# A change to a kernel

A Trainium2 kernel in raw Bass. Each change is traced through the code before it is run; then its result is given, and at the end why.

## The inputs

From the reference program:

~~~python
kernel_name = 'mk_vit_tower_d2_tok_img256_r4_281842'
~~~

The reference program's inputs, by name, type and shape:

~~~text
x: float32 [16, 64, 128, 64]
L0_tok_W: float32 [64, 1152]
L0_attn_qkv_w: float32 [192, 64]
L0_attn_qkv_b: float32 [192]
L0_attn_proj_w: float32 [64, 64]
L0_attn_proj_b: float32 [64]
L0_attn_bias_table: float32 [104]
L0_ffn_route_id: int32 [64]
L0_ffn_Wi: float32 [128, 64]
L0_ffn_bi: float32 [128]
L0_ffn_Wr: float32 [2, 16, 128, 128]
L0_ffn_br: float32 [2, 16, 128]
L0_ffn_Ws: float32 [2, 1, 128, 128]
L0_ffn_bs: float32 [2, 1, 128]
L0_ffn_Wo: float32 [64, 128]
L0_ffn_bo: float32 [64]
L1_attn_qkv_w: float32 [192, 64]
L1_attn_proj_w: float32 [64, 64]
L1_attn_proj_b: float32 [64]
L1_ffn_Wg: float32 [64, 8]
L1_ffn_bg: float32 [8]
L1_ffn_W1: float32 [8, 64, 128]
L1_ffn_b1: float32 [8, 128]
L1_ffn_W2: float32 [8, 128, 64]
L1_ffn_b2: float32 [8, 64]
~~~

## The kernel

This version passes the check below. Parts that the changes do not touch are left out, as marked.

~~~python
from contextlib import ExitStack
import concourse.bass as bass
from concourse import mybir
F32 = mybir.dt.float32
BF16 = mybir.dt.bfloat16
I32 = mybir.dt.int32
ALU = mybir.AluOpType
ACT = mybir.ActivationFunctionType
AX = mybir.AxisListType
B, C, T, V_LEN = 16, 64, 128, 64
N_TOK = 1024
P = 128
JT = N_TOK // P
H, HD = 8, 8
HID = 128
E = 8
G = 4
EPS = 1e-5
PARTS = 3
PROD = PARTS * PARTS * HD
WINDOW = 7
K_MAX = 96
K_NAT = 96
K_ALL = K_MAX + PARTS
UNITS = 16
HEAD_GROUPS = [(0, 1, 2, 3, 4, 5, 6, 7)]
ROWS_H = 0
HEADS = 4
SUPER = 32
SUPERS = 4
N_ACC = SUPERS // 2
LEAD = 14
TURN = 5
RING_USES = SUPER + 1
TILES = 8
ATTN = SUPERS * SUPER
DMA_QK = (PARTS + 1) * PARTS * 16
DMA_MAX = HEADS * 16
N_TILES = 2 * B * ATTN
FAR = 2.0 ** 100
SIDE_BANKS = {
    "TOKA": ((1,), (0,)), "TOKB": ((0,),), "TOKC": ((0,),), "TR": ((0,),), "QK": ((0, 1),), "QV": ((0, 1),),
    "CT": ((0,), (1,)), "OTR": ((0,),), "PROJ": ((0, 1),), "H1": ((0, 1),), "L0": ((0,), (1,)),
    "L1": ((0,), (1,)), "WO": ((0,),), "GATE": ((0, 1),), "MT": ((0,),), "OUT": ((0,),), "FY0": ((1,),),
}
class Lin:
    def __init__(self, k, c):
        self.k, self.c = k, c
    def __add__(self, n):
        return Lin(self.k + n.k, self.c + n.c) if isinstance(n, Lin) else Lin(self.k, self.c + n)
    __radd__ = __add__
    def __sub__(self, n):
        return self + (-n)
    def __mul__(self, n):
        return Lin(self.k * n, self.c * n)
    __rmul__ = __mul__
def side_parts(stages):
    for name, b, *more in stages:
        n = {"RL": 4 * PARTS, "SCR": 1 + PARTS}.get(name, max(len(SIDE_BANKS.get(name, ())), 1))
        for k in range(n):
            yield (name, b, k, k == n - 1, *more)
def buffer_of(a, b):
    if isinstance(b, int):
        if (a, b) == (0, 0):
            return 1
        if (a, b) == (1, B - 1):
            return 0
    return a
def loads_before(a, b):
    if isinstance(b, int):
        if (a, b) == (0, 0):
            return 0
        if (a, b) == (1, B - 1):
            return b
    return b - 1 if a == 0 else b + 1
def tiles_before_free(a, b):
    if a == 0:
        return 0 if isinstance(b, int) and b == 0 else (2 * b - 2) * ATTN
    return 2 * b * ATTN if isinstance(b, int) and b == B - 1 else (2 * b + 1) * ATTN
def side_schedule(r, f1, f2, f3, first=False, last=False):
    at = {n: [] for n in range(2 * ATTN)}
    def put(n, name, b, *more, every=2):
        for k, part in enumerate(side_parts([(name, b, *more)])):
            at[n + every * k].append(part)
    def middle_of(b, n):
        for dn, name, *more in ((0, "CT"), (5, "OTR"), (8, "PROJ", 0), (11, "LN1", "a"),
                                (17, "LN2", "a"), (18, "BO"), (25, "TR", "a"), (28, "H1"), (32, "L0"),
                                (38, "L1"), (44, "WO"), (47, "LN1", "1"), (53, "LN2", "1"),
                                (61, "TR", "1"), (64, "QK", 1), (68, "QV", 1)):
            put(n + dn, name, b, *more)
    def short_middle_of(b, n):
        for dn, name, *more in ((0, "CT"), (4, "OTR"), (6, "PROJ", 0), (8, "LN1", "a"),
                                (12, "LN2", "a"), (12, "BO"), (18, "TR", "a"), (20, "H1"), (22, "L0"),
                                (26, "L1"), (30, "WO"), (32, "LN1", "1"), (36, "LN2", "1"),
                                (42, "TR", "1"), (44, "QK", 1), (46, "QV", 1), (54, "SCR", 1),
                                (54, "VC", 1), (58, "RL", 1)):
            put(n + dn, name, b, *more, every=0 if name in ("SCR", "RL") else 2)
    if first:
        put(0, "ZK", 1)
        short_middle_of(r, 4)
        put(72, "HO0", r + 1)
    else:
        put(2, "SCR", r, 1)
        put(3, "VC", r, 1)
        put(16, "RL", r, 1)
    if f2:
        put(4, "LX", r + 2, 0)
    if f1:
        put(4, "CT", r - 1)
        put(10, "OTR", r - 1)
        put(13, "PROJ", r - 1, 1)
        put(16, "LN1", r - 1, "m")
        put(22, "LN2", r - 1, "m")
        put(30, "TR", r - 1, "m")
        put(33, "GATE", r - 1)
        put(40, "RANK", r - 1)
        put(44, "MT", r - 1)
        put(48, "FW", r - 1)
        for k in range(E + 1):
            put(51 + 3 * k, f"FY{k}", r - 1)
        put(82, "OUT", r - 1)
    if f2:
        put(78, "TOKA", r + 2)
        put(83, "LX", r + 2, 1)
        put(97, "TOKB", r + 2)
        put(102, "TOKC", r + 2)
        put(105, "LN1", r + 2, "0")
        put(111, "LN2", r + 2, "0")
        put(119, "TR", r + 2, "0")
        put(122, "QK", r + 2, 0)
        put(126, "QV", r + 2, 0)
        put(131, "VC", r + 2, 0)
        put(135, "SCR", r + 2, 0)
        put(144, "RL", r + 2, 0)
        put(232, "HO0", r + 2)
    if f3:
        put(96, "WCL", r + 1)
        put(120, "WCA", r + 1)
        if last:
            put(130, "ZK", 0)
            short_middle_of(r + 1, 135)
        else:
            middle_of(r + 1, 133)
    put(150, "HO1", r)
    for parts in at.values():
        banks = [bk for x in parts if x[0] in SIDE_BANKS for bk in SIDE_BANKS[x[0]][x[2]]]
        assert len(banks) == len(set(banks)), parts
    return at
def program_phases():
    start = [("TOKA", 0), ("TOKB", 0), ("TOKC", 0), ("LN1", 0, "0"), ("LN2", 0, "0"), ("TR", 0, "0"),
             ("QK", 0, 0), ("QV", 0, 0), ("LX", 1, 0), ("TOKA", 1), ("SCR", 0, 0), ("VC", 0, 0), ("LX", 1, 1),
             ("RL", 0, 0), ("HO0", 0), ("TOKB", 1), ("TOKC", 1), ("LN1", 1, "0"), ("LN2", 1, "0")]
    first = {n: [] for n in range(ATTN)}
    for n, *stages in ((2, ("TR", 1, "0")), (5, ("QK", 1, 0)), (9, ("QV", 1, 0)),
                       (13, ("VC", 1, 0)), (14, ("SCR", 1, 0)), (26, ("RL", 1, 0)), (56, ("WCL", 0)),
                       (80, ("WCA", 0))):
        for k, part in enumerate(side_parts(stages)):
            first[n + 2 * k].append(part)
    ending = side_schedule(B - 1, True, False, False)
    last = {n: [] for n in range(ATTN)}
    end = []
    for n in sorted(ending):
        for x in ending[n]:
            if x[0] in ("SCR", "VC", "RL"):
                continue
            if n < ATTN:
                last[n].append(x)
            else:
                end.append(x)
    f1 = side_schedule(B, True, False, False)
    end += [x for n in sorted(f1) for x in f1[n] if x[0] not in ("SCR", "VC", "RL", "HO1")]
    return [
        ("serial", None, 0, list(side_parts(start))),
        ("first", None, 0, first),
        ("pair", 0, ATTN, side_schedule(0, False, True, True, first=True)),
        ("pair", 1, 3 * ATTN, side_schedule(1, True, True, True)),
        *(("pair", r, ATTN + 2 * ATTN * r, side_schedule(r, True, True, True)) for r in range(2, B - 2)),
        ("pair", B - 2, ATTN + 2 * ATTN * (B - 2), side_schedule(B - 2, True, False, True, last=True)),
        ("last", None, ATTN * (2 * B - 1), last),
        ("serial", None, 0, end),
    ]
LOOP_FROM, LOOP_TO = 2, B - 2
def side_counts(side, before):
    found, now = {}, dict(before)
    steps = side if isinstance(side, dict) else {0: side}
    for s in sorted(steps):
        for n, (name, _, k, is_last, *_) in enumerate(steps[s]):
            found[s, n] = dict(now)
            if is_last:
                now[name] = now.get(name, 0) + 1
            if name in SIDE_BANKS:
                for bk in SIDE_BANKS[name][k]:
                    now[f"bank{bk}"] = now.get(f"bank{bk}", 0) + 1
    return found, now
NAMES = ["LX", "TOKA", "TOKB", "TOKC", "LN1", "LN2", "TR", "QK", "QV", "SCR", "VC", "RL", "HO0", "HO1",
         "CT", "OTR", "ZK", "PROJ", "BO", "H1", "L0", "L1", "WO", "GATE", "RANK", "MT", "OUT", "WCL", "WCA",
         "bank0", "bank1", "FW"] + [f"FY{k}" for k in range(E + 1)]
def counted_phases():
    now, out = dict.fromkeys(NAMES, 0), []
    for phase in program_phases():
# ... lines 201 to 206 left out
        else:
            found, now = side_counts(side, now)
        out.append((*phase, found))
    return out
def super_of(kind, it, q):
    n = q // SUPERS
    if kind == "first":
        a, b = 0, n
    elif kind == "last":
# ... lines 216 to 220 left out
    else:
        a, b = (1, B - 1) if isinstance(it, int) and it == B - 2 else (0, it + 2)
    return a, b, q % 2, q % SUPERS // 2
def before_phase(kind, it):
    if kind == "first":
        return None
    if kind == "last":
        return 1, B - 2
    return (0, 0) if isinstance(it, int) and it == 0 else (1, it - 1)
def tower_kernel(nc, x, w_dft, dft, const, onehot, qk_w, v_w, pw, qk_scale, wi, routed, shared, wo, bo,
                 table, route, wg, w1, b2, w2, out):
    with ExitStack() as ctx:
        def sb(name, shape, dt=F32):
            return ctx.enter_context(nc.sbuf_tensor(name, shape, dt))
        def bank(name):
            return ctx.enter_context(nc.psum_tensor(name, [P, 512], F32))
        def sem(name):
            return ctx.enter_context(nc.semaphore(name))
        QA = [sb(f"q_rows{a}", [K_ALL, H, N_TOK], BF16) for a in (0, 1)]
        KA = [sb(f"k_rows{a}", [K_ALL, H, N_TOK], BF16) for a in (0, 1)]
        VZ = [sb(f"v_padded{a}", [P, JT, H, 32]) for a in (0, 1)]
        prob = sb("prob", [P, TILES, 512])
        mx = sb("tile_max", [P, 2, HEADS, 4, 2])
        neg_max = sb("neg_max", [P, 2, HEADS, 4])
        mres = sb("max_residue", [P, 2, HEADS, 4])
        mpart = sb("max_parts", [P, 2, HEADS, PARTS, 4], BF16)
        mrow = sb("max_rows", [PARTS * 4 * HEADS, 2, P], BF16)
        acc_sb = sb("acc_sb", [P, N_TOK])
        xt = sb("x_rows", [P, 8, 256])
# ... lines 250 to 253 left out
        XT = sb("ln_rows", [P, 512])
        Vn = sb("v_natural", [P, JT, 64])
        rec = sb("reciprocals", [P, 2, 4, H])
        OT = sb("attn_or_mask_rows", [P, 512])
        MTf = OT
        WC = sb("group_weights", [P, G, 2, HID + 1])
        WS = sb("shared_weights", [P, 2, HID + 1])
        HE = sb("hidden", [P, E, N_TOK])
        AB, QF = HE[:, 4, :], HE[:, 5, :]
        PT = HE[:, 6:8, :].rearrange("p e n -> p (e n)").bitcast(BF16)[:, 0:PARTS * N_TOK]\
            .rearrange("p (i n) -> p i n", i=PARTS)
        yacc = sb("y_sum", [P, 512])
        gs = sb("gate_scores", [P, JT, E])
# ... lines 267 to 270 left out
        CT = sb("const", [P, P + 200])
# ... lines 272 to 278 left out
        WQK = [sb(f"w_qk{a}", [P, P]) for a in (0, 1)]
        WV = [sb(f"w_v{a}", [P, 64]) for a in (0, 1)]
        WP = [sb(f"w_proj{a}", [P, 64]) for a in (0, 1)]
# ... lines 282 to 288 left out
        MS = sb("mask_far", [P, E, HID], BF16)
        WI = sb("w_in", [P, HID])
        WO = sb("w_out", [P, 64])
        bob = sb("b_out", [P, 64])
        WG = sb("w_gate", [P, E])
# ... lines 294 to 299 left out
        scr = [nc.dram_tensor(f"q_scratch{a}", (PARTS, 64, N_TOK), BF16, kind="Internal").ap()
               for a in (0, 1)]
        scr_k = [nc.dram_tensor(f"k_scratch{a}", (H, PARTS, HD, N_TOK), BF16, kind="Internal").ap()
                 for a in (0, 1)]
        NAT = [bank("nat0"), bank("nat1"), bank("nat2")]
        ST = [bank("st0"), bank("st1")]
        ACC = bank("acc")
        SIDE = [bank("side0"), bank("side1")]
        s_dft = sem("dft_in")
        s_rows = [sem("onehot_rows0"), sem("onehot_rows1")]
        s_rest, s_late = sem("late_weights"), sem("late_shared")
        s_dma, s_dve, s_pool, s_pe, s_act = (sem(n) for n in
                                             ("set_dma", "set_dve", "set_pool", "set_pe", "set_act"))
        nat_ready, nat_free, negm_ready = sem("nat_ready"), sem("nat_free"), sem("negm_ready")
        mchain, parts_ready, keys_clear = sem("mchain"), sem("parts_ready"), sem("keys_clear")
        maxrow_in = [sem("maxrow_in0"), sem("maxrow_in1")]
        st_ready, exp_done, pv_done = sem("st_ready"), sem("exp_done"), sem("pv_done")
        acc_free = sem("acc_free")
        side_full = [sem("side_full0"), sem("side_full1")]
        side_free = [sem("side_free0"), sem("side_free1")]
        x_in, x_used, edge_in, ab_ready = sem("x_in"), sem("x_used"), sem("edge_in"), sem("ab_ready")
        h0n_ready, h1n_ready, ho0, ho1 = sem("h0n_ready"), sem("h1n_ready"), sem("ho0"), sem("ho1")
        ln_d, ln_p, xt_ready, xt_used = sem("ln_d"), sem("ln_p"), sem("xt_ready"), sem("xt_used")
        qk_act, split_p, vn_ready, vc_done = sem("qk_act"), sem("split_p"), sem("vn_ready"), sem("vc_done")
        scr_out = sem("scr_out")
        qk_in = [sem("qk_in0"), sem("qk_in1")]
        tail_d, hres, rec_ready = sem("tail_d"), sem("hres"), sem("rec_ready")
        bo_done, hid_ready, wc_in, wc_ready = sem("bo_done"), sem("hid_ready"), sem("wc_in"), sem("wc_ready")
        gate_d, gate_p, mt_ready = sem("gate_d"), sem("gate_p"), sem("mt_ready")
        fw_ready, he_ready, y_ready, ot_ready = (sem(n) for n in
                                                 ("fw_ready", "he_ready", "y_ready", "ot_ready"))
        out_ready, out_dma = sem("out_ready"), sem("out_dma")
        sp_passed, pe_passed, pool_passed = sem("sp_passed"), sem("pe_passed"), sem("pool_passed")
        PHASES = counted_phases()
        block = ctx.enter_context(nc.Block())
        def counter(reg):
            def at(n):
                if isinstance(n, Lin):
                    if n.k:
                        assert n.k * LOOP_FROM + n.c > 0 and n.k > 0, (n.k, n.c)
                        return reg[0] * n.k + n.c
                    n = n.c
                return max(n, 0)
            return at
        def run_phases(eng, reg, body):
            for kind, it, n0, side, found in PHASES:
                if kind == "loop":
                    with eng.Fori(LOOP_FROM, LOOP_TO) as r:
                        reg[0] = r
                        body("pair", it, n0, side, found)
                else:
                    body(kind, it, n0, side, found)
        def over(n, d):
            return Lin(n.k // d, n.c // d) if isinstance(n, Lin) else n // d
        def n_tiles(kind):
            return 2 * ATTN if kind == "pair" else ATTN
        def vc_index(a, b):
            if a == 1:
                return 2 * b + 3 if isinstance(b, Lin) or b < B - 1 else 2 * b + 2
            return 2 * b if isinstance(b, Lin) or b > 0 else 1
        HALVES = (slice(0, 64), slice(64, P))
        ON = sq
        N_SET = {}
# ... lines 363 to 367 left out
        SET_DVE, SET_POOL, SET_PE, SET_ACT = 13, 8, 2, 0
        SET_WF, SET_BIAS, LATE = 3, 9, 8
        @block.sync
        def _(eng):
            reg = [None]
            at = counter(reg)
            def alone(_):
                eng.sem_inc(sp_passed, 1)
            def load(dst, src, done=s_dma):
                eng.dma_start(dst, src).then_inc(done, 16)
                N_SET[done] = N_SET.get(done, 0) + 16
            def load_x(b, half):
                item = x[b if isinstance(b, int) else reg[0] * b.k + b.c]
                for hh in range(2):
                    eng.dma_start((x_first if (b, half) == (0, 1) else xt)[64 * hh:64 * hh + 64, :, :],
                                  item.rearrange("c (m h j) v -> c m h (j v)", h=2, j=4)
                                  [:, 8 * half:8 * half + 8, hh]).then_inc(x_in, 16)
                if half == 0:
                    for hh in range(2):
                        eng.dma_start(xe[64 * hh:64 * hh + 64, :], item[:, T - 1, :]).then_inc(edge_in, 16)
# ... lines 388 to 391 left out
            load_x(0, 1)
            twice = (slice(0, 64), slice(64, P))
            load(CT[:, 0:P], const[:, 0:P])
            load(CT[:, P:P + 200], const[:, 4 * P:4 * P + 200])
# ... lines 396 to 420 left out
            def onehot_rows(a):
                for i in range(PARTS):
                    row = PROD + WINDOW * i
                    load(QA[a][row:row + WINDOW, :, :],
                         hot[0:WINDOW, :].unsqueeze(1).to_broadcast([WINDOW, H, N_TOK]), s_rows[a])
                    load(KA[a][row:row + WINDOW, :, :],
                         bias_parts[:, i, :].unsqueeze(1).to_broadcast([WINDOW, H, N_TOK]), s_rows[a])
            def late_loads():
                for half in twice:
                    load(B2[half.start + E:half.start + 2 * E, :], b2[0:E], s_rest)
                    for a in (0, 1):
                        for c in range(HEADS):
                            for g in range(2):
                                row, head = half.start + HD * (2 * c + g), HD * (HEADS * g + c)
                                load(WP[a][row:row + HD, :], pw[a, head:head + HD], s_rest)
                for e in range(E):
                    load(b1[:, e:e + 1], w1[64, e].unsqueeze(1), s_rest)
                load(routes[:, :], route.unsqueeze(0), s_rest)
            eng.wait_ge(s_dve, SET_BIAS)
            eng.wait_ge(s_pool, SET_POOL)
            onehot_rows(1)
            def max_dma(kind, it, n0, q, last=False):
                a, b, g, half = super_of(kind, it, q)
                v0 = over(n0, SUPER)
                turn = RING_USES * (v0 + q + 1) + (0 if last else TURN)
                alone(eng.wait_ge(nat_free, at(turn + 1)))
                for hh in range(HEADS):
                    eng.dma_start(QA[buffer_of(a, b)][K_MAX:K_ALL, HEADS * g + hh, half * 512:half * 512 + 512],
                                  mrow[4 * PARTS * hh:4 * PARTS * hh + 4 * PARTS, q % 2, :])\
                        .then_inc(maxrow_in[q % 2], 16)
            def side_stage(stage, n, tile=0):
                name, b, k, _, *more = stage
                if name in ("RL", "SCR") and tile:
                    alone(eng.wait_ge(st_ready, tile))
                if name == "LX":
                    half = more[0]
                    alone(eng.wait_ge(x_used, at(2 * b + half)))
                    load_x(b, half)
                elif name == "SCR":
                    u = buffer_of(more[0], b)
                    if k == 0:
                        alone(eng.wait_ge(split_p, at(4 * (n["SCR"] + 1))))
                        alone(eng.wait_ge(qk_in[u], at(DMA_QK * loads_before(more[0], b))))
                        eng.dma_start(scr[u].rearrange("i p n -> p i n"), PT[0:64, :, :]).then_inc(scr_out, 16)
                    else:
                        eng.dma_start(scr_k[u][:, k - 1], PT[64:P, k - 1, :]).then_inc(scr_out, 16)
                elif name == "RL":
                    a = more[0]
                    u = buffer_of(a, b)
                    if k == 0:
                        alone(eng.wait_ge(scr_out, at(16 * (1 + PARTS) * (n["RL"] + 1))))
                        alone(eng.wait_ge(st_ready, at(tiles_before_free(a, b))))
                        if a == 1 and b in (0, B - 1):
                            alone(eng.wait_ge(keys_clear, 1 if b == 0 else 2))
                    i, j = k // (PARTS + 1), k % (PARTS + 1)
                    if j < PARTS:
                        row = PARTS * HD * i + HD * j
                        eng.dma_start(QA[u][row:row + HD, :, :],
                                      scr[u][i, 0:64, :].rearrange("(h d) n -> d h n", d=HD))\
                            .then_inc(qk_in[u], 16)
                    else:
                        eng.dma_start(KA[u][PARTS * HD * i:PARTS * HD * (i + 1), :, :],
                                      scr_k[u].rearrange("h j d n -> (j d) h n")).then_inc(qk_in[u], 16)
                elif name == "WCL":
                    if b == 0:
                        eng.wait_ge(s_rest, N_SET[s_rest])
                    alone(eng.wait_ge(hid_ready, at(6 * b)))
                    for g in range(G):
                        idx = b * G + g if isinstance(b, int) else reg[0] * (b.k * G) + (b.c * G + g)
                        e = eng.value_load(routes[0:1, bass.ds(idx, 1)], min_val=0, max_val=15)
                        eng.dma_start(WC[:, g, :, :], routed[bass.ds(e, 1)].squeeze(0)).then_inc(wc_in, 16)
                elif name == "OUT":
                    item = b if isinstance(b, int) else reg[0] * b.k + b.c
                    alone(eng.wait_ge(out_ready, at(b + 1)))
                    eng.dma_start(out[item].rearrange("(p j) d -> p j d", j=JT), ot[:, :, :])\
                        .then_inc(out_dma, 16)
            def body(kind, it, n0, side, found):
                if kind == "serial":
                    for k, stage in enumerate(side):
                        side_stage(stage, found[0, k])
                        if stage[0:2] == ("RL", 0) and stage[3] and n0 == 0:
                            onehot_rows(0)
                            late_loads()
                    return
                if kind == "first":
                    max_dma(kind, it, n0, 0)
                for n in range(n_tiles(kind)):
                    ahead = n + SUPER + LEAD
                    if ahead % SUPER == TURN:
                        q = ahead // SUPER - 1
                        if kind != "last" or q < SUPERS:
                            max_dma(kind, it, n0, q, last=(kind == "last" and q == SUPERS - 1))
                    for k, stage in enumerate(side[n]):
                        side_stage(stage, found[n, k], n0 + n if kind == "first" or kind == "pair" and 0 < it < B - 2 else 0)
            run_phases(eng, reg, body)
            alone(eng.wait_ge(out_dma, at(16 * B)))
        @block.tensor
        def _(eng):
            reg = [None]
            at = counter(reg)
            eng.wait_ge(s_dft, 48)
            for part, w in enumerate((w_low, HE[0:18, 0:2, :])):
                wv = w.rearrange("f a (o c) -> f a o c", c=64)
                for o in range(32):
                    for c in (0, 64):
                        mm = eng.matmul(SIDE[part][c:c + 64, o * 16:o * 16 + 16], wv[:, o // 16, o % 16, :],
                                        dftc[:, :], start=(o == 0), stop=True, skip_group_check=True)
                mm.then_inc(s_pe, 1)
# ... lines 529 to 533 left out
            def side_bank(n, k, use=0, passed=None):
                eng.wait_ge(side_free[k], at(n[f"bank{k}"] + use))
                if passed is not None:
                    eng.sem_inc(passed, 1)
                return SIDE[k]
            def natural(n, rows, w, cols):
                both = side_bank(n, 0), side_bank(n, 1)
                for j in range(4):
                    for par, half in enumerate(HALVES):
                        mm = eng.matmul(both[par][:, j * cols:j * cols + cols], rows[half, j * P:j * P + P],
                                        w[half, :], start=(j == 0), stop=True, skip_group_check=True)
                        if j == 3:
                            mm.then_inc(side_full[par], 1)
            def tok_block(n, dst, cols, rhs):
                for j in range(4):
                    mm = eng.matmul(dst[:, 0:cols], Wf[:, j, :, :].rearrange("p a o -> p (a o)"), rhs(j),
                                    start=(j == 0), stop=(j == 3))
                return mm
            def side_stage(stage, n, tile, slot):
                name, b, k, is_last, *more = stage
                if name in ("TOKA", "TOKB"):
                    half = name == "TOKB"
                    eng.wait_ge(x_in, at(32 * (2 * b + half + 1)))
                    if name == "TOKA" and k == 0:
                        eng.wait_ge(edge_in, at(32 * (b + 1)))
                        tok_block(n, side_bank(n, 1), 64, lambda j: xe[:, :]).then_inc(side_full[1], 1)
                        return
                    bk = side_bank(n, 0)
                    xv = (x_first if half and b == 0 else xt)[:, :, :].rearrange("p m (j v) -> p m j v", j=4)
                    for j in range(4):
                        mm = eng.matmul(bk[:, :], Wf[:, j, :, :].rearrange("p a o -> p (a o)"),
# ... lines 565 to 581 left out
                elif name == "QK":
                    eng.wait_ge(xt_ready, at(n["TR"]))
                    both = side_bank(n, 0), side_bank(n, 1)
                    for par, half in enumerate(HALVES):
                        eng.matmul(both[par][:, :], WQK[more[0]][half, :], XT[half, :],
                                   start=True, stop=True).then_inc(side_full[par], 1)
                elif name == "QV":
                    natural(n, XT, WV[more[0]], 64)
                elif name == "CT":
                    eng.wait_ge(acc_free, at(N_ACC * n["CT"] + k + 1))
# ... lines 592 to 604 left out
                elif name == "PROJ":
                    eng.wait_ge(ot_ready, at(n["PROJ"] + 1))
                    natural(n, OT, WP[more[0]], 64)
                elif name == "H1":
                    eng.wait_ge(xt_ready, at(n["TR"]))
# ... lines 610 to 668 left out
                    if e == E - 1:
                        mm.then_inc(side_full[1], 1)
                elif name == "OUT":
                    eng.wait_ge(y_ready, at(b + 1))
                    eng.sem_inc(pe_passed, 1)
                    bk = side_bank(n, 0, 0, pe_passed)
                    for j in range(4):
                        mm = eng.transpose(bk[:, j * P:j * P + P], yacc[:, j * P:j * P + P], ident)
                    mm.then_inc(side_full[0], 1)
            def turn(n0, q, last=False):
                place = 0 if last else TURN
                v = over(n0, SUPER) + q
                eng.wait_ge(parts_ready, at(v))
                eng.wait_ge(nat_free, at(RING_USES * v + place - len(NAT) + 1))
                eng.matmul(NAT[place % len(NAT)][0:PARTS * 4 * HEADS, 0:P],
                           mpart[:, (q - 1) % 2, :, :, :].rearrange("p h i q -> p (h i q)"),
                           ident_b[:, :], start=True, stop=True).then_inc(nat_ready, 1)
            def nat(kind, it, n0, m):
                q, j = m // SUPER, m % SUPER
                a, b, g, half = super_of(kind, it, q)
                u = buffer_of(a, b)
                if q % SUPERS == 0 and j == 0:
                    if a == 0 and b < 2:
                        eng.wait_ge(s_rows[u], 2 * PARTS * 16)
                    eng.wait_ge(qk_in[u], at(DMA_QK * (loads_before(a, b) + 1)))
                place = j + (j >= TURN)
                eng.wait_ge(nat_free, at(RING_USES * (over(n0, SUPER) + q) + place - len(NAT) + 1))
                h, c, kh = HEADS * g + j // 8, half * 512 + j % 8 // 2 * P, j % 2
                eng.matmul(NAT[place % len(NAT)][:, :], QA[u][0:K_NAT, h, c:c + P],
                           KA[u][0:K_NAT, h, kh * 512:kh * 512 + 512], start=True, stop=True)\
                    .then_inc(nat_ready, 1)
            def hidden_out(side, found, n, back):
                for name, b, *_ in side.get(n, ()):
                    if name == "FW":
                        eng.wait_ge(he_ready, at(2 * E * (b + 1) - back))
            def scores(kind, it, n0, n, side, found):
                q, i = n // SUPER, n % SUPER
                a, b, g, half = super_of(kind, it, q)
                u = buffer_of(a, b)
                if i == 0:
                    eng.wait_ge(maxrow_in[q % 2], at(DMA_MAX * (over(n0, 2 * SUPER) + q // 2 + 1)))
                eng.wait_ge(exp_done, at(n0 + n - 1))
                hidden_out(side, found, n, 1)
                hidden_out(side, found, n - 1, 0)
                t, h = i // HEADS, HEADS * g + i % HEADS
                eng.matmul(ST[n % 2][:, :], KA[u][0:K_ALL, h, t * P:t * P + P],
                           QA[u][0:K_ALL, h, half * 512:half * 512 + 512], start=True, stop=True)\
                    .then_inc(st_ready, 1)
            def pv(a, b, g, n0, first_tile):
                t = first_tile % SUPER // HEADS
                q = first_tile // SUPER
                if t == 0 and g == 0:
                    eng.wait_ge(acc_free, at(over(n0, 2 * SUPER) + q // 2))
                    if q % SUPERS == 0:
                        eng.wait_ge(vc_done, at(vc_index(a, b)))
                eng.wait_ge(exp_done, at(n0 + first_tile + HEADS))
                for hh in range(HEADS):
                    mm = eng.matmul(ACC[32 * hh:32 * hh + 32, :], VZ[buffer_of(a, b)][:, t, HEADS * g + hh, :],
                                    prob[:, (first_tile + hh) % TILES, :],
                                    start=(t == 0 and g == 0), stop=(t == JT - 1 and g == 1),
                                    skip_group_check=True)
                mm.then_inc(pv_done, 1)
            def body(kind, it, n0, side, found):
                if kind == "serial":
                    for k, stage in enumerate(side):
                        side_stage(stage, found[0, k], N_TILES, 0)
                    return
                if kind == "first":
                    eng.wait_ge(s_dve, SET_DVE)
                    eng.wait_ge(s_pool, SET_POOL)
# ... lines 739 to 742 left out
                for n in range(n_tiles(kind)):
                    if kind == "first" and n == LATE:
                        eng.wait_ge(s_rest, N_SET[s_rest])
                    for k, stage in enumerate(side[n]):
                        side_stage(stage, found[n, k], n0 + n, n)
                    ahead = n + SUPER + LEAD
                    q = ahead // SUPER
                    if ahead % SUPER == TURN and (kind != "last" or q <= SUPERS):
                        turn(n0, q, last=(kind == "last" and q == SUPERS))
                    scores_first = n % HEADS >= 2
                    if scores_first:
                        scores(kind, it, n0, n, side, found)
                    if kind != "last" or q < SUPERS:
                        nat(kind, it, n0, ahead)
                    if not scores_first:
                        scores(kind, it, n0, n, side, found)
                    if n % HEADS == 1 and n > 1:
                        done = n - 1 - HEADS
                        a, b, g, _ = super_of(kind, it, done // SUPER)
                        pv(a, b, g, n0, done)
                    elif n == 1 and kind != "first":
                        pv(*before_phase(kind, it), 1, n0, -HEADS)
                if kind == "last":
                    a, b, g, _ = super_of(kind, it, SUPERS - 1)
                    pv(a, b, g, n0, ATTN - HEADS)
            run_phases(eng, reg, body)
        @block.scalar
        def _(eng):
# ... lines 771 to 773 left out
            def full(n, k, use=0):
                eng.wait_ge(side_full[k], at(n[f"bank{k}"] + use + 1))
                return SIDE[k]
            by_patch = AB[:, :].rearrange("p (j v n) -> p j v n", j=JT, n=2)
            def by_parity(tile, par):
                return tile.rearrange("p (j a q) -> p a j q", j=4, a=2)[:, par]
            def half_patches(bk, half):
                v = bk[:, :].rearrange("p (m v) -> p m v", m=8)
                eng.activation(by_patch[0:64, :, :, half], v[0:64], ACT.Copy)
                if half == 1:
                    eng.activation(by_patch[64:P, JT - 1, :, 0], v[64:P, 0, :], ACT.Copy)
                return eng.activation(by_patch[64:P, 0:JT - 1, :, half], v[64:P, 1:8, :], ACT.Copy)
            def side_stage(stage, n):
                name, b, k, is_last, *more = stage
                if name == "TOKA" and k == 0:
                    eng.wait_ge(h0n_ready, at(b))
                    eng.wait_ge(y_ready, at(n["FY8"]))
# ... lines 791 to 811 left out
                elif name == "QK":
# ... lines 813 to 816 left out
                    for par in range(2):
                        bk = full(n, par)
                        eng.activation(by_parity(QF, par), bk[:, :].rearrange("p (j q) -> p j q", j=4),
                                       ACT.Identity, bias=bqk[more[0]][:, 0:1], scale=scl[:, 0:1])\
                            .then_inc(side_free[par], 1)
                elif name == "OTR":
# ... lines 823 to 861 left out
            def hidden(b, n, slot):
                eng.wait_ge(h1n_ready, at(n["WO"]))
                eng.wait_ge(y_ready, at(b))
                eng.wait_ge(h0n_ready, at(n["TOKC"]))
                eng.wait_ge(scr_out, at(16 * (1 + PARTS) * n["QK"]))
                for e in range(E):
                    both = SIDE if e % 2 == 0 else (ST[slot % 2], ST[(slot + 1) % 2])
# ... lines 869 to 874 left out
            def acc_out(half, n0, q):
                if q % SUPERS == 1:
                    eng.wait_ge(tail_d, at(2 * (over(n0, ATTN) + q // SUPERS)))
                eng.wait_ge(pv_done, at(over(n0 + SUPER * (q + 1), HEADS)))
                eng.activation(acc_sb[:, half * 512:half * 512 + 512], ACC[:, :], ACT.Copy)\
                    .then_inc(acc_free, 1)
            def body(kind, it, n0, side, found):
# ... lines 882 to 887 left out
                for n in range(n_tiles(kind)):
                    if kind == "first" and n == LATE:
                        eng.wait_ge(s_rest, N_SET[s_rest])
                    for k, stage in enumerate(side[n]):
                        if stage[0] == "FW":
                            hidden(stage[1], found[n, k], n)
                    eng.wait_ge(st_ready, at(n0 + n + 1))
                    if n % HEADS == 0:
                        eng.wait_ge(pv_done, at(over(n0 + n - HEADS, HEADS)))
                    eng.activation(prob[:, n % TILES, :], ST[n % 2][:, :], ACT.Exp).then_inc(exp_done, 1)
                    if n % (2 * SUPER) == 2:
                        q = n // SUPER - 1
                        if q >= 0:
                            acc_out(q % SUPERS // 2, n0, q)
                        elif kind != "first":
                            acc_out(1, n0, q)
                    for k, stage in enumerate(side[n]):
                        side_stage(stage, found[n, k])
                if kind == "last":
                    acc_out(1, n0, SUPERS - 1)
            run_phases(eng, reg, body)
        @block.vector
        def _(eng):
# ... lines 911 to 913 left out
            def step(ins):
                ins.then_inc(s_dve, 1)
                done[0] += 1
                eng.wait_ge(s_dve, done[0])
            for tile in (QA[0], KA[0]):
                ins = eng.memset(tile[64:K_ALL, :, :], 0.0)
            step(ins)
            step(eng.memset(KA[0][K_MAX:K_ALL, :, :], 1.0))
            eng.wait_ge(s_pe, 2)
            for part in range(2):
                for hh in range(2):
                    src = SIDE[part][64 * hh:64 * hh + 64, :].rearrange("c (o a p) -> c a o p", a=2, p=8)
                    for a in range(2):
                        ins = eng.tensor_copy(
                            Wf[64 * hh:64 * hh + 64, :, a, 32 * part:32 * part + 32].rearrange("c j o -> c o j"),
                            src[:, a, :, 4 * hh:4 * hh + 4])
            step(ins)
# ... lines 931 to 947 left out
            for half in HALVES:
                for e in range(E):
                    at_e = slice(half.start, half.start + E)
                    ins = eng.tensor_scalar(MS[at_e, e, :],
                                            ident[at_e, half.start + e:half.start + e + 1].to_broadcast([E, HID]),
# ... lines 953 to 956 left out
            def full(n, k, use=0):
                eng.wait_ge(side_full[k], at(n[f"bank{k}"] + use + 1))
                return SIDE[k]
            def nat3(bk):
                return bk[:, :].rearrange("p (j c) -> p j c", j=JT)
            def nat4(bk, cols):
                return bk[:, 0:4 * cols].rearrange("p (j c) -> p j c", j=4)
            def passed_both(n):
                for par in range(2):
                    eng.wait_ge(side_free[par], at(n[f"bank{par}"] + 1))
            def side_stage(stage, n):
                name, b, k, is_last, *more = stage
                if name == "ZK":
                    eng.wait_ge(st_ready, ATTN if b == 1 else ATTN * (2 * B - 2))
                    eng.memset(KA[b][64:K_MAX, :, :], 0.0).then_inc(keys_clear, 1)
                elif name == "TOKC":
                    eng.wait_ge(ho0, at(b))
# ... lines 974 to 977 left out
                elif name == "LN1":
                    src = {"0": h0n, "a": h0c, "1": h1n, "m": h1c}[more[0]]
                    k = n["LN1"]
                    eng.wait_ge(ln_p, at(6 * k))
                    if more[0] == "0":
                        eng.wait_ge(h0n_ready, at(b + 1))
                    elif more[0] == "1":
                        eng.wait_ge(h1n_ready, at(b + 1))
                    else:
# ... lines 987 to 991 left out
                elif name == "QV":
                    eng.wait_ge(vc_done, at(n["QV"]))
                    for par in range(2):
                        bk = full(n, par)
                        eng.tensor_tensor(Vn[:, par::2, :], nat4(bk, 64),
                                          bv[more[0]][:, :].unsqueeze(1).to_broadcast([P, 4, 64]), ALU.add)\
                            .then_inc(side_free[par], 1)
                    passed_both(n)
                    eng.sem_inc(vn_ready, 1)
                    eng.sem_inc(xt_used, 1)
                elif name == "CT":
                    bk = full(n, k)
                    eng.wait_ge(hres, at(n["CT"]))
                    heads = bk[:, :].rearrange("p (j h d) -> p j h d", j=4, d=16)
                    eng.reciprocal(rec[:, k, :, :], heads[:, :, :, HD:HD + 1].rearrange("p j h o -> p j (h o)"))\
                        .then_inc(rec_ready, 1)
                    eng.wait_ge(rec_ready, at(2 * n["CT"] + k + 1))
                    eng.tensor_tensor(ON[:, 4 * k:4 * k + 4, :].rearrange("p j (h d) -> p j h d", d=HD),
                                      heads[:, :, :, 0:HD],
                                      rec[:, k, :, :].unsqueeze(3).to_broadcast([P, 4, H, HD]), ALU.mult)\
                        .then_inc(side_free[k], 1)
                    eng.wait_ge(side_free[k], at(n[f"bank{k}"] + 1))
                    eng.sem_inc(tail_d, 1)
                elif name == "PROJ":
                    h, turn = (h0c, ho0) if more[0] == 0 else (h1c, ho1)
                    eng.wait_ge(turn, at(b + 1))
                    for par in range(2):
# ... lines 1019 to 1064 left out
            def rows_out(n0, q, last=False):
                place = 0 if last else TURN
                use = RING_USES * (over(n0, SUPER) + q) + place
                eng.wait_ge(maxrow_in[(q - 1) % 2], at(DMA_MAX * (over(n0, 2 * SUPER) + (q - 1) // 2)))
                eng.wait_ge(nat_ready, at(use + 1))
                eng.tensor_copy(mrow[:, (q - 1) % 2, :], NAT[place % len(NAT)][0:PARTS * 4 * HEADS, 0:P])\
                    .then_inc(nat_free, 1)
            def reduce_tile(n0, m):
                q, j = m // SUPER, m % SUPER
                place = j + (j >= TURN)
                eng.wait_ge(nat_ready, at(RING_USES * (over(n0, SUPER) + q) + place + 1))
                if j == 0:
                    eng.wait_ge(negm_ready, at(over(n0, SUPER) + q - 1))
                eng.tensor_reduce(mx[:, q % 2, j // 8, j % 8 // 2, j % 2:j % 2 + 1], NAT[place % len(NAT)][:, :],
                                  AX.X, ALU.max).then_inc(nat_free, 1)
            def super_max(n0, q):
                v = over(n0, SUPER) + q
                eng.wait_ge(nat_free, at(RING_USES * (v + 1)))
                eng.wait_ge(parts_ready, at(v - 1))
                eng.tensor_reduce(neg_max[:, q % 2, :, :], mx[:, q % 2, :, :, :], AX.X, ALU.max, negate=True)\
                    .then_inc(negm_ready, 1)
            def body(kind, it, n0, side, found):
                if kind == "serial":
                    for k, stage in enumerate(side):
                        side_stage(stage, found[0, k])
                    return
                if kind == "first":
                    for m in range(SUPER + LEAD):
                        if m % SUPER == TURN:
# ... lines 1094 to 1115 left out
        def _(eng):
            reg = [None]
            at = counter(reg)
            def alone(_):
                eng.sem_inc(pool_passed, 1)
            n_set = [0]
            def clear(ap, value=0.0):
                eng.memset(ap, value).then_inc(s_pool, 1)
                n_set[0] += 1
                eng.wait_ge(s_pool, n_set[0])
# ... lines 1126 to 1138 left out
            def wide(col):
                return ln_s[:, col, :].unsqueeze(2).to_broadcast([P, JT, 64])
            def side_stage(stage, n):
# ... lines 1142 to 1165 left out
                elif name == "QK":
                    q = n["QK"]
                    for par in range(2):
                        alone(eng.wait_ge(side_free[par], at(n[f"bank{par}"] + 1)))
                    alone(eng.wait_ge(scr_out, at(16 * (1 + PARTS) * q)))
                    eng.tensor_scalar(PT[:, 0, :], QF[:, :], 1.0, 0.0, ALU.mult, ALU.add).then_inc(split_p, 1)
                    alone(eng.wait_ge(split_p, at(4 * q + 1)))
# ... lines 1173 to 1177 left out
                elif name == "VC":
                    a = more[0]
                    alone(eng.wait_ge(vn_ready, at(n["VC"] + 1)))
                    alone(eng.wait_ge(pv_done, at(over(tiles_before_free(a, b), HEADS))))
                    for g in range(2):
                        heads = slice(HEADS * g, HEADS * g + HEADS)
# ... lines 1184 to 1217 left out
            def split_max(n0, q):
                v = over(n0, SUPER) + q
                alone(eng.wait_ge(negm_ready, at(v + 1)))
                alone(eng.wait_ge(nat_ready, at(RING_USES * (v - 1) + TURN + 1)))
                p, nm, rs = mpart[:, q % 2], neg_max[:, q % 2, :, :], mres[:, q % 2, :, :]
                eng.tensor_scalar(p[:, :, 0, :], nm, 1.0, 0.0, ALU.mult, ALU.add).then_inc(mchain, 1)
                alone(eng.wait_ge(mchain, at(3 * v + 1)))
                eng.tensor_tensor(rs, nm, p[:, :, 0, :], ALU.subtract).then_inc(mchain, 1)
                alone(eng.wait_ge(mchain, at(3 * v + 2)))
                eng.tensor_scalar(p[:, :, 1, :], rs, 1.0, 0.0, ALU.mult, ALU.add).then_inc(mchain, 1)
                alone(eng.wait_ge(mchain, at(3 * v + 3)))
                eng.tensor_tensor(p[:, :, 2, :], rs, p[:, :, 1, :], ALU.subtract).then_inc(parts_ready, 1)
# ... lines 1230 to 1246 left out
def kernel(**inputs):
# ... lines 1248 to 1253 left out
    def rows(*parts, n=P):
        m = np.concatenate([np.asarray(p, f).reshape(-1, p.shape[-1]) for p in parts])
        return np.concatenate([m, np.zeros((n - m.shape[0], m.shape[1]), f)])
# ... lines 1257 to 1265 left out
    for g, heads in enumerate(HEAD_GROUPS):
# ... lines 1267 to 1277 left out
    arrays["const"] = np.concatenate(
        [eye, *comb, np.tile(low, (P, 1)), np.tile(upp, (P, 1)), eye[:, 0:64] + eye[:, 64:128],
# ... lines 1280 to 1303 left out
    aps = {k: nc.dram_tensor(f"in_{k}", v.shape, _mybir.dt.from_np(v.dtype), kind="ExternalInput").ap()
           for k, v in arrays.items()}
    result = nc.dram_tensor("out_h", (B, N_TOK, 64), F32, kind="ExternalOutput").ap()
# ... lines 1307 to 1310 left out
~~~

## The check

Each version is built for the chip and then run in the instruction-level simulator with its race detector on. The run must end, and the outputs must be finite and agree with the reference within bounds. A version can fail by a data race, a semaphore race, a deadlock, NaN or inf, wrong values, a read of memory that it has not written, or a refusal by the build. The simulator fills memory that was never written with NaN and refuses most reads of bytes that still belong to an earlier tile.

## Change 1, to the kernel above

~~~diff
--- before.py
+++ after.py
@@ -56,7 +56,7 @@
     __rmul__ = __mul__
 def side_parts(stages):
     for name, b, *more in stages:
-        n = {"RL": 4 * PARTS, "SCR": 1 + PARTS}.get(name, max(len(SIDE_BANKS.get(name, ())), 1))
+        n = {"RL": 8 * PARTS, "SCR": 1 + PARTS}.get(name, max(len(SIDE_BANKS.get(name, ())), 1))
         for k in range(n):
             yield (name, b, k, k == n - 1, *more)
 def buffer_of(a, b):
@@ -102,7 +102,7 @@
     else:
         put(2, "SCR", r, 1)
         put(3, "VC", r, 1)
-        put(16, "RL", r, 1)
+        put(16, "RL", r, 1, every=1)
     if f2:
         put(4, "LX", r + 2, 0)
     if f1:
@@ -131,7 +131,7 @@
         put(126, "QV", r + 2, 0)
         put(131, "VC", r + 2, 0)
         put(135, "SCR", r + 2, 0)
-        put(144, "RL", r + 2, 0)
+        put(144, "RL", r + 2, 0, every=1)
         put(232, "HO0", r + 2)
     if f3:
         put(96, "WCL", r + 1)
@@ -155,7 +155,7 @@
                        (13, ("VC", 1, 0)), (14, ("SCR", 1, 0)), (26, ("RL", 1, 0)), (56, ("WCL", 0)),
                        (80, ("WCA", 0))):
         for k, part in enumerate(side_parts(stages)):
-            first[n + 2 * k].append(part)
+            first[n + (1 if part[0] == "RL" else 2) * k].append(part)
     ending = side_schedule(B - 1, True, False, False)
     last = {n: [] for n in range(ATTN)}
     end = []
@@ -322,7 +322,7 @@
         ln_d, ln_p, xt_ready, xt_used = sem("ln_d"), sem("ln_p"), sem("xt_ready"), sem("xt_used")
         qk_act, split_p, vn_ready, vc_done = sem("qk_act"), sem("split_p"), sem("vn_ready"), sem("vc_done")
         scr_out = sem("scr_out")
-        qk_in = [sem("qk_in0"), sem("qk_in1")]
+        qk_in = [[sem(f"qk_in{u}_heads{g}") for g in range(2)] for u in range(2)]
         tail_d, hres, rec_ready = sem("tail_d"), sem("hres"), sem("rec_ready")
         bo_done, hid_ready, wc_in, wc_ready = sem("bo_done"), sem("hid_ready"), sem("wc_in"), sem("wc_ready")
         gate_d, gate_p, mt_ready = sem("gate_d"), sem("gate_p"), sem("mt_ready")
@@ -460,7 +460,8 @@
                     u = buffer_of(more[0], b)
                     if k == 0:
                         alone(eng.wait_ge(split_p, at(4 * (n["SCR"] + 1))))
-                        alone(eng.wait_ge(qk_in[u], at(DMA_QK * loads_before(more[0], b))))
+                        for g in range(2):
+                            alone(eng.wait_ge(qk_in[u][g], at(DMA_QK * loads_before(more[0], b))))
                         eng.dma_start(scr[u].rearrange("i p n -> p i n"), PT[0:64, :, :]).then_inc(scr_out, 16)
                     else:
                         eng.dma_start(scr_k[u][:, k - 1], PT[64:P, k - 1, :]).then_inc(scr_out, 16)
@@ -472,15 +473,17 @@
                         alone(eng.wait_ge(st_ready, at(tiles_before_free(a, b))))
                         if a == 1 and b in (0, B - 1):
                             alone(eng.wait_ge(keys_clear, 1 if b == 0 else 2))
-                    i, j = k // (PARTS + 1), k % (PARTS + 1)
+                    i, j = k // (PARTS + 1) % PARTS, k % (PARTS + 1)
+                    g = k // (PARTS * (PARTS + 1))
+                    heads = slice(HEADS * g, HEADS * g + HEADS)
                     if j < PARTS:
                         row = PARTS * HD * i + HD * j
-                        eng.dma_start(QA[u][row:row + HD, :, :],
-                                      scr[u][i, 0:64, :].rearrange("(h d) n -> d h n", d=HD))\
-                            .then_inc(qk_in[u], 16)
+                        eng.dma_start(QA[u][row:row + HD, heads, :],
+                                      scr[u][i, 0:64, :].rearrange("(h d) n -> d h n", d=HD)[:, heads, :])\
+                            .then_inc(qk_in[u][g], 16)
                     else:
-                        eng.dma_start(KA[u][PARTS * HD * i:PARTS * HD * (i + 1), :, :],
-                                      scr_k[u].rearrange("h j d n -> (j d) h n")).then_inc(qk_in[u], 16)
+                        eng.dma_start(KA[u][PARTS * HD * i:PARTS * HD * (i + 1), heads, :],
+                                      scr_k[u][heads].rearrange("h j d n -> (j d) h n")).then_inc(qk_in[u][g], 16)
                 elif name == "WCL":
                     if b == 0:
                         eng.wait_ge(s_rest, N_SET[s_rest])
@@ -690,7 +693,9 @@
                 if q % SUPERS == 0 and j == 0:
                     if a == 0 and b < 2:
                         eng.wait_ge(s_rows[u], 2 * PARTS * 16)
-                    eng.wait_ge(qk_in[u], at(DMA_QK * (loads_before(a, b) + 1)))
+                    eng.wait_ge(qk_in[u][0], at(DMA_QK * (loads_before(a, b) + 1)))
+                if q % SUPERS == 1 and j == 0:
+                    eng.wait_ge(qk_in[u][1], at(DMA_QK * (loads_before(a, b) + 1)))
                 place = j + (j >= TURN)
                 eng.wait_ge(nat_free, at(RING_USES * (over(n0, SUPER) + q) + place - len(NAT) + 1))
                 h, c, kh = HEADS * g + j // 8, half * 512 + j % 8 // 2 * P, j % 2
~~~

### Trace

1. Hunks in order.
 - `side_parts`: RL parts go from 12 to 24.
 - `side_schedule` and `program_phases`: three RL placements get a spacing of 1 instead of 2 (steps 16 and 144 of a pair, step 26 of `first`).
 - `qk_in` becomes a 2x2 list of semaphores, by buffer u and head group g.
 - SCR: the wait on earlier loads becomes two waits.
 - RL: `i`, `j`, `g` and `heads` are derived from k. The transfers to `QA[u]` and `KA[u]` from `scr[u]` and `scr_k[u]` cover 4 heads each.
 - `nat`: the wait for g=0 stays at `q % SUPERS == 0`, and one for g=1 is added at `q % SUPERS == 1`.

2. Part indices, from `i, j = k // (PARTS + 1) % PARTS, k % (PARTS + 1)` and `g = k // (PARTS * (PARTS + 1))`, with PARTS=3.
 - k=0 gives i=0, j=0, g=0. k=11 gives 11//4%3=2, j=3, g=0.
 - k=12 gives 12//4%3=0, j=0, g=1. k=23 gives 5%3=2, j=3, g=1.
 - Each g therefore has 3 values of i times 4 of j, 12 transfers, at 16 each 192.
 - `DMA_QK = (PARTS + 1) * PARTS * 16` is 4*3*16=192. Each semaphore gains exactly 192 per load, and the unchanged constant is right per group.

3. Coverage of the destinations.
 - For one g, QA rows are `24*i + 8*j` with j in 0..2: starts 0, 8, 16, 24, ..., 64, so rows 0..71, heads 4g..4g+3. KA rows are 0..23, 24..47, 48..71 in the same heads. Both g together write what the old 12 transfers wrote.
 - One-hot and bias rows start at `PROD`=72 and end at 92. The max rows are 96..98. No new write crosses into them.

4. Shapes.
 - QA destination: [8, 4, 1024]. Source: `scr[u][i, 0:64, :]` rearranged to [8, 8, 1024], then `[:, heads, :]`, [8, 4, 1024].
 - KA destination: [24, 4, 1024]. Source: `scr_k[u][heads]` is (4, 3, 8, 1024), and "(j d) h n" gives [24, 4, 1024]. The j stride 8192 equals 8 times the d stride 1024, so j and d merge.
 - The SBUF side takes its partitions from dim 0. bf16 offsets are multiples of 8 KiB, which the Trainium skill's SBUF page accepts as element aligned. Legality closes.

5. Do the readers wait for the right group? `super_of` returns `q % 2` as the group and `q % SUPERS // 2` as the half.
 - Within an item q%4 = 0, 1, 2, 3 gives g = 0, 1, 0, 1.
 - The first read of g=1 heads is m with q%4=1, j=0. There `eng.wait_ge(qk_in[u][1], ...)` precedes the matmul.
 - q%4=2 and 3 follow on the same tensor queue, after both waits.
 - `scores` has no `qk_in` wait of its own, but it runs 46 tiles behind `nat` (LEAD 14 plus SUPER 32) on the same engine, so both head groups' waits come before the scores that read them. `s_rows` is still waited at q%4=0.

6. Could two loads' increments satisfy one wait? The values are `DMA_QK * (loads_before + 1)`. Buffer 1: (0,0) has 0 before and waits 192; (1,0) has 1 and waits 384; (1,14) has 15 and waits 3072. Buffer 0: (0,1) waits 192, (0,15) waits 2880, (1,15) waits 3072.
 - A later load into u starts after `wait_ge(st_ready, tiles_before_free)`. For (1,0) that is 128 score tiles, after the first item's g=0 and g=1 waits on the tensor queue.
 - For (0, r+2) it is (2r+2)*128, the end of item (0, r+1). For (1,15) it is 3840, the end of (0,15).
 - No semaphore moves toward a next load before the prior wait has passed. The Trainium skill's DMA page warns that a shared semaphore's intermediate value says nothing of which transfer landed; here each wait is for the full sum of all 12 transfers in the group.

7. Is the DRAM scratch safe? SCR part 0 rewrites `scr[u]`, while earlier RL transfers may still be reading it.
 - The loop `for g in range(2)` waits both groups at 192*loads_before, the full total of all earlier loads of u, before the write.
 - Parts 1..3 write `scr_k[u]` and are issued later by the same sequencer, after that wait. Both group waits are there.
 - RL k=0 waits `scr_out` at 64*(n["RL"]+1). `n["RL"]` rises only on `is_last`, now k=23, so all 24 parts of one load belong to one count.

8. Spacing and step bounds. Pair: 16..39 (formerly 16..38) and 144..167 (formerly 144..166), inside 0..255. `first`: 26..49, inside 0..127. RL is absent from `SIDE_BANKS`, so bank assertions and bank counts do not move. The short middles use `every=0` and put all 24 at one step (62 in pair 0, 193 in pair 14). `last` and `end` skip RL.

9. Could the pacing wait `eng.wait_ge(st_ready, tile)` deadlock? At n=39 SP needs n0+39 scores, that is local tiles 0..38.
 - Tiles from 32 need `maxrow_in` for q=1. `max_dma` fires when (n+46)%32=5, so at n=23 with q=69//32-1=1, before the stages of step 23. Thus it is already issued.
 - For 144..167: n=151 issues q=5 for scores from n=160; tile 166 is covered.
 - In `first`, n=49 needs scores through tile 48; q=1 is issued at n=23.
 - Loads are needed by `nat` at n=82 (q=4) and n=114 (q=5), or n=210 and n=242. SP issues them by 49, 39 and 167. None is waited for before it is issued.

10. The tight tail: pair 14 loads (1,15) at step 193 without pacing, after the SCR at 189. `nat` needs g=0 at n=210; SP's next `max_dma` is at n=215. All 24 transfers precede it on the queue, and the extra 12 add time only. `keys_clear` is waited at k=0, before every KA write.

11. Start: `stage[0:2] == ("RL", 0) and stage[3]` fires at k=23, so `onehot_rows(0)` and `late_loads` are issued once. Before `first`, the tensor body is partly left out; a prefill through `nat` would meet q=1 at m=32 and take the added wait. Any other use of `qk_in` in unseen lines cannot be checked; the printed uses are all converted.

12. Resources: two more semaphores, of the 256 on the core by the Trainium skill, of which some are reserved. No SBUF or PSUM is added. Each transfer has fewer rows or heads than before, so the descriptor limit is further away.

13. Weighing. No fault was found. The riskiest new access is the g=1 head read of `QA[u]` and `KA[u]`, closed by `eng.wait_ge(qk_in[u][1], at(DMA_QK * (loads_before(a, b) + 1)))`; the next is the rewrite of scratch, closed by the two-group wait in SCR. The version is expected to pass, with residual doubt in the unseen lines.

Verdict before the run: it passes the check (chance of passing: 90 in 100).

### Result

The version passed the check. It also gave the right result on a Trainium2 chip.

## Why change 1 passed

A near version failed with a semaphore race:

~~~text
SemaphoreRace: PE (I-4940) waits for semaphore $144 qk_in1 >= 192, which can be met by SP (I-128) (incremented it to 16), SP (I-129) (incremented it to 32), SP (I-130) (incremented it to 48), SP (I-131) (incremented it to 64), SP (I-132) (incremented it to 80), SP (I-133) (incremented it to 96), SP (I-134) (incremented it to 112), SP (I-135) (incremented it to 128), SP (I-136) (incremented it to 144), SP (I-137) (incremented it to 160), SP (I-138) (incremented it to 176), SP (I-139) (incremented it to 192) and also by SP (I-140) (incremented it to 208), SP (I-141) (incremented it to 224), SP (I-142) (incremented it to 240), SP (I-143) (incremented it to 256), SP (I-144) (incremented it to 27 [cut]
~~~

From that version to this one:

~~~diff
--- before.py
+++ after.py
@@ -35,5 +35,5 @@
 TILES = 8
 ATTN = SUPERS * SUPER
-DMA_QK = 2 * (PARTS + 1) * PARTS * 16
+DMA_QK = (PARTS + 1) * PARTS * 16
 DMA_MAX = HEADS * 16
 N_TILES = 2 * B * ATTN
@@ -323,5 +323,5 @@
         qk_act, split_p, vn_ready, vc_done = sem("qk_act"), sem("split_p"), sem("vn_ready"), sem("vc_done")
         scr_out = sem("scr_out")
-        qk_in = [sem("qk_in0"), sem("qk_in1")]
+        qk_in = [[sem(f"qk_in{u}_heads{g}") for g in range(2)] for u in range(2)]
         tail_d, hres, rec_ready = sem("tail_d"), sem("hres"), sem("rec_ready")
         bo_done, hid_ready, wc_in, wc_ready = sem("bo_done"), sem("hid_ready"), sem("wc_in"), sem("wc_ready")
@@ -461,5 +461,6 @@
                     if k == 0:
                         alone(eng.wait_ge(split_p, at(4 * (n["SCR"] + 1))))
-                        alone(eng.wait_ge(qk_in[u], at(DMA_QK * loads_before(more[0], b))))
+                        for g in range(2):
+                            alone(eng.wait_ge(qk_in[u][g], at(DMA_QK * loads_before(more[0], b))))
                         eng.dma_start(scr[u].rearrange("i p n -> p i n"), PT[0:64, :, :]).then_inc(scr_out, 16)
                     else:
@@ -480,8 +481,8 @@
                         eng.dma_start(QA[u][row:row + HD, heads, :],
                                       scr[u][i, 0:64, :].rearrange("(h d) n -> d h n", d=HD)[:, heads, :])\
-                            .then_inc(qk_in[u], 16)
+                            .then_inc(qk_in[u][g], 16)
                     else:
                         eng.dma_start(KA[u][PARTS * HD * i:PARTS * HD * (i + 1), heads, :],
-                                      scr_k[u][heads].rearrange("h j d n -> (j d) h n")).then_inc(qk_in[u], 16)
+                                      scr_k[u][heads].rearrange("h j d n -> (j d) h n")).then_inc(qk_in[u][g], 16)
                 elif name == "WCL":
                     if b == 0:
@@ -693,7 +694,7 @@
                     if a == 0 and b < 2:
                         eng.wait_ge(s_rows[u], 2 * PARTS * 16)
-                    eng.wait_ge(qk_in[u], at(DMA_QK * loads_before(a, b) + DMA_QK // 2))
+                    eng.wait_ge(qk_in[u][0], at(DMA_QK * (loads_before(a, b) + 1)))
                 if q % SUPERS == 1 and j == 0:
-                    eng.wait_ge(qk_in[u], at(DMA_QK * (loads_before(a, b) + 1)))
+                    eng.wait_ge(qk_in[u][1], at(DMA_QK * (loads_before(a, b) + 1)))
                 place = j + (j >= TURN)
                 eng.wait_ge(nat_free, at(RING_USES * (over(n0, SUPER) + q) + place - len(NAT) + 1))
~~~

The easiest place to break is the first read of a head group in `nat`, issued while the other group's transfers may still be in flight. One load is 24 transfers, 12 for each g.

The near version counted all 24 on one semaphore per buffer and waited for `DMA_QK * loads_before(a, b) + DMA_QK // 2`. With its `DMA_QK` of 384 and no earlier load, that is 192. The message shows PE (I-4940) waiting for `qk_in1 >= 192`, which SP (I-128) to (I-139) can meet, and also SP (I-140) onward. The first dozen is group 0; the next belongs to group 1. So 192 could be reached without every group 0 transfer landing.

The rule comes from the message and from the Trainium skill's DMA page: completion is not FIFO per issuing engine, and an intermediate value does not tell which bytes landed.

Here `.then_inc(qk_in[u][g], 16)` gives each group its own count. 12 transfers of 16 make 192, and `eng.wait_ge(qk_in[u][0], ...)` and `eng.wait_ge(qk_in[u][1], ...)` ask for full totals. The next load of the buffer cannot add early: RL's `k == 0` part waits `st_ready` for the previous user's scores, which follow both waits on the tensor queue. SCR waits both groups before rewriting scratch. Stale reads by the near version on a chip were not run.

The trace in hindsight. The forecast was right. Step 6 decided it, with step 2's count: each wait is "for the full sum of all 12 transfers in the group", and the near version's message shows what a half sum allows. Step 5 placed the group 1 wait correctly. Two points leaned on left-out lines: step 6's item order, since `super_of` is partly unprinted though `before_phase` and `n0` agree with it, and step 11's prefill and unseen uses of `qk_in`. The pass settles those doubts for the simulator; the chip run gave the right result.

To carry over. When a batch of DMA loads is split so that a reader may start on the first part, check that each part is waited for at its full total and has its own semaphore, unless the reader already knows that the whole batch has landed, or the later part's increments are ordered after the wait or after the first part's increments, since a partial count on a shared semaphore can otherwise be met by the later part's transfers.
